# A change to a kernel

A Trainium2 kernel in raw Bass. Each change is traced through the code before it is run; then its result is given, and at the end why.

## The inputs

From the reference program:

~~~python
kernel_name = 'mk_decoder_postln_d1_seqx_r4_68b6b9'
~~~

The reference program's inputs, by name, type and shape:

~~~text
x: float32 [16, 112, 256]
ctx_1024: float32 [16, 375, 256]
L0_attn_ln0_w: float32 [256]
L0_attn_ln0_b: float32 [256]
L0_attn_ln1_w: float32 [4, 256]
L0_attn_ln1_b: float32 [4, 256]
L0_attn_ln2_w: float32 [4, 256]
L0_attn_ln2_b: float32 [4, 256]
L0_attn_time_decay: float32 [4, 256]
L0_attn_time_first: float32 [4, 256]
L0_attn_tmk: float32 [4, 256]
L0_attn_tmv: float32 [4, 256]
L0_attn_tmr: float32 [4, 256]
L0_attn_Wk: float32 [4, 256, 256]
L0_attn_Wv: float32 [4, 256, 256]
L0_attn_Wr: float32 [4, 256, 256]
L0_attn_Wo: float32 [4, 256, 256]
L0_attn_cmk: float32 [4, 256]
L0_attn_cmr: float32 [4, 256]
L0_attn_Wck: float32 [4, 1024, 256]
L0_attn_Wcv: float32 [4, 256, 1024]
L0_attn_Wcr: float32 [4, 256, 256]
L0_xattn_Wq: float32 [256, 256]
L0_xattn_bq: float32 [256]
L0_xattn_Wk: float32 [256, 256]
L0_xattn_bk: float32 [256]
L0_xattn_Wv: float32 [256, 256]
L0_xattn_bv: float32 [256]
L0_xattn_Wp: float32 [256, 256]
L0_xattn_bp: float32 [256]
L0_ffn_w_router: float32 [256, 8]
L0_ffn_w_gating: float32 [256, 8]
L0_ffn_w_gate: float32 [8, 256, 1024]
L0_ffn_w_up: float32 [8, 256, 1024]
L0_ffn_w_down: float32 [8, 1024, 256]
~~~

## The kernel

This version passes the check below. Parts that the changes do not touch are left out, as marked.

~~~python
from contextlib import ExitStack
import concourse.bass as bass
from concourse import mybir
from concourse.alu_op_type import AluOpType as ALU
FP32 = mybir.dt.float32
F32R = mybir.dt.float32r
ACT = mybir.ActivationFunctionType
AX = mybir.AxisListType
P = 128
B, T, C = 16, 112, 256
L, F = 4, 1024
CB = C // P
G = 4
GROUPS = B // G
STEPS = L * GROUPS
# ... lines 16 to 21 left out
FT = F // P
# ... lines 23 to 25 left out
S = 375
STILES = 3
ST = S // STILES
CG = 2
# ... lines 30 to 32 left out
WH = 2 * CB * FB * P + FB * C
GATE_TEMP = 0.1
N = B * T
# ... lines 36 to 61 left out
def load_context(engine, io, ct, ct_in, j):
    engine.dma_start(ct[j % 2], io["ctx_t"][:, :, j * CG * S:(j + 1) * CG * S]).then_inc(ct_in[j % 2], 16)
def rwkv_phase(nc, g, io, ctx):
    tiles = ExitStack()
    with tiles:
        def sb(name, shape, dt=FP32):
            return tiles.enter_context(nc.sbuf_tensor(name, shape, dt))
        def sem(name):
            return ctx.enter_context(nc.semaphore(name))
# ... lines 71 to 95 left out
        with nc.sbuf_tensor("mix_ck", [P, CB, G, T], FP32) as t:
            mixed["ck"] = t
        ckl = sb("ckl", [P, CB, G * T], F32R)
        with nc.sbuf_tensor("kf", [P, FT, G * T], FP32) as t:
# ... lines 100 to 103 left out
        cth = sb("cth", [T, G, C])
# ... lines 105 to 141 left out
        arg_ready, side_ready, exp_ready = sem("arg_ready"), sem("side_ready"), sem("exp_ready")
# ... lines 143 to 147 left out
        cr_done, cth_ready = sem("cr_done"), sem("cth_ready")
        cv_done, cq_done, x_done = sem("cv_done"), sem("cq_done"), sem("x_done")
# ... lines 150 to 167 left out
        def sync(sp):
            xv = io["x"].rearrange("b t c -> t b c")
            def load_x(c):
                sp.dma_start(x[:, c * G:(c + 1) * G, :], xv[:, c * G:(c + 1) * G, :]).then_inc(x_in[c], 16)
            load_x(0)
            sp.dma_start(ln0w[:], io["ln0_w"].partition_broadcast(T)).then_inc(params_in, 16)
            sp.dma_start(ln0b[:], io["ln0_b"].partition_broadcast(T)).then_inc(params_in, 16)
            sp.dma_start(prm[:, :, :, 0:NPRM_IN], io["prm"]).then_inc(params_in, 16)
# ... lines 176 to 178 left out
            def load_stage(l, name):
# ... lines 180 to 182 left out
                sp.dma_start(stage[name], io["w_" + name][l].rearrange("p b c -> p (b c)")).then_inc(stage_in[name], 16)
# ... lines 184 to 198 left out
            sp.wait_ge(wlo_ready["cv"], STEPS // GROUPS)
            sp.dma_start(g["wkv"][:], io["wkv"]).then_inc(g["wkv_in"], 16)
            load_context(sp, io, g["ct"], g["ct_in"], 0)
        def vector(dve):
# ... lines 203 to 210 left out
            def chunk(m):
                c = m % GROUPS
                return x[:, c * G:(c + 1) * G, :]
# ... lines 214 to 238 left out
            def input_stats(m):
                dve.wait_ge(x_in[m], 16)
                if m >= 2:
                    dve.wait_ge(shift_ready[0], m - 1)
                stats(0, chunk(m))
# ... lines 244 to 252 left out
            def mix1(m):
                after(difference(m))
                for name, mu in zip(("k", "v", "r"), ("tmk", "tmv", "tmr")):
                    for b in range(CB):
                        dve.scalar_tensor_tensor(mixed[name][:, b], diff[:, b], param(m, b, mu),
                                                 h[1][:, b, :, 0:T], ALU.mult, ALU.add).then_inc(mix1_ready, 1)
            def mix2(m, i, name, mu):
                for b in range(CB):
                    dve.wait_ge(past_ready, 2 * CB * m + CB * i + b + 1)
                    dve.scalar_tensor_tensor(mixed[name][:, b], h[2][:, b, :, 1:T1], param(m, b, mu),
                                             mixed[name][:, b], ALU.mult, ALU.add).then_inc(mix2_ready, 1)
# ... lines 264 to 269 left out
            def wkv_arguments(m):
# ... lines 271 to 279 left out
                dve.tensor_tensor(tokens(dp), at(pp, 0), at(pp, 1), ALU.subtract).then_inc(arg_ready, 1)
                dve.tensor_tensor(tokens(dk), at(kp, 1), at(pp, 1), ALU.subtract).then_inc(arg_ready, 1)
                for b in range(CB):
                    dve.scalar_tensor_tensor(du[:, b], kp[:, b, :, 1:T1], param(m, b, "u"),
                                             pp[:, b, :, 0:T], ALU.add, ALU.subtract).then_inc(arg_ready, 1)
# ... lines 285 to 291 left out
            def wkv_denominator(m):
                dve.wait_ge(exp_ready, 4 * m + 4)
                dve.tensor_tensor(tokens(dp), tokens(eu), at(bb, 0), ALU.add).then_inc(den_ready, 1)
            sums = {}
            def wkv_numerator(m):
                du = rw[m % 2]
                after(did(dve.tensor_tensor(tokens(dk), tokens(eu), tokens(v), ALU.mult)))
                sums[m] = did(dve.tensor_tensor(tokens(du), tokens(dk), at(aa, 0), ALU.add))
            def wkv_gated(m):
# ... lines 301 to 303 left out
                dve.scalar_tensor_tensor(du[:], th[:], 1.0, du[:], ALU.add, ALU.mult).then_inc(num_ready, 1)
            def wkv_out(m):
                dve.wait_ge(rec_ready, m + 1)
                dve.wait_ge(mix1_ready, 6 * min(m + 2, STEPS))
# ... lines 308 to 310 left out
                n = did(dve.scalar_tensor_tensor(tokens(dk), tokens(dk), 2.0, at(e1b, 1), ALU.subtract, ALU.mult))
# ... lines 312 to 315 left out
            def add_wkv(m):
                xc = chunk(m)
                dve.wait_ge(wo_done, m + 1)
                return did(dve.tensor_tensor(xc.rearrange("p (i g) c -> p i (g c)", i=2),
                                             xc.rearrange("p (i g) c -> p i (g c)", i=2), pair[0][0:T], ALU.add))
            def low_ck(m):
                dve.wait_ge(ckh_ready, m + 1)
                dve.tensor_tensor(ckl[:], mixed["ck"][:].rearrange("p b g t -> p b (g t)"), ckh[:], ALU.subtract)\
                    .then_inc(ckl_ready, 1)
            def low_kf(m, j):
                dve.wait_ge(kfh_ready, FT // 2 * m + j + 1)
                dve.tensor_tensor(kfl[j], kf[j], kfh[:, 2 * j:2 * j + 2], ALU.subtract)\
                    .then_inc(kfl_ready, 1)
            def low_weights(l, name, high, used, per):
# ... lines 330 to 332 left out
                for i in range(2):
                    half = slice(i * HALF, (i + 1) * HALF)
                    if i or l == 0:
                        ins = dve.tensor_tensor(low[name][LOW[l][i]], stage[name][:, half], high[:, half], ALU.subtract)
                ins.then_inc(wlo_ready[name], 1)
            def early_weights(l, name, count):
                tile = low[name][LOW[l][0]]
                dve.wait_ge(early_ready, count)
                did(dve.tensor_tensor(tile, stage[name][:, 0:HALF], tile, ALU.subtract))
            def gate_channel(m):
                for i in range(2):
                    g2 = slice(2 * i, 2 * i + 2)
                    if i == 0:
                        dve.wait_ge(cth_ready, m + 1)
                    dve.wait_ge(cv_done, 2 * m + i + 1)
                    dve.scalar_tensor_tensor(cth[:, g2], cth[:, g2], 1.0,
                                             pair[3][0:T, i].rearrange("p (g c) -> p g c", c=C),
                                             ALU.add, ALU.mult).then_inc(cq_done, 1)
            def add_channel(m):
                xc = chunk(m)
                for i in range(2):
                    g2 = slice(2 * i, 2 * i + 2)
                    dve.wait_ge(cq_done, 2 * m + i + 1)
                    dve.scalar_tensor_tensor(xc[:, g2], cth[:, g2], 0.5, xc[:, g2], ALU.mult, ALU.add)\
                        .then_inc(x_done, 1)
# ... lines 358 to 364 left out
            for name, mu in (("pmk", "cmk"), ("pmr", "cmr")):
                p, c = PRM[name], PRM[mu]
                dve.tensor_scalar(prm[:, :, :, p:p + 1], prm[:, :, :, c:c + 1], -1.0, 1.0, ALU.mult, ALU.add)\
                    .then_inc(w_ready, 1)
            dve.wait_ge(w_ready, 5)
            input_stats(0)
            rsqrt(0, 0)
            after(normalise(0, chunk(0)))
            dve.wait_ge(params_in, 48)
            scale_and_bias(0)
            stats(1, chunk(0))
            input_stats(1)
# ... lines 377 to 380 left out
            input_stats(2)
# ... lines 382 to 384 left out
            stats(1, chunk(1))
            rsqrt(0, 2)
            set_shift(0)
            input_stats(3)
# ... lines 389 to 398 left out
            stats(1, chunk(2))
# ... lines 400 to 406 left out
            for s in range(STEPS + 1):
                if valid(s):
                    after(add_wkv(s))
                    stats(2, chunk(s))
# ... lines 411 to 424 left out
                if s == STEPS - 1:
# ... lines 426 to 428 left out
                if valid(s) and s < STEPS - 1:
# ... lines 430 to 432 left out
                if valid(s):
                    low_ck(s)
                    if s == STEPS - 1:
# ... lines 436 to 438 left out
                    if s % GROUPS == 2 and s + GROUPS < STEPS:
                        early_weights(s // GROUPS + 1, "ck", 2 * (s // GROUPS) + 1)
                if valid(s + 3):
                    if s + 3 >= GROUPS:
                        dve.wait_ge(x_done, 2 * (s + 3 - GROUPS + 1))
                    stats(1, chunk(s + 3))
# ... lines 445 to 448 left out
                if valid(s):
                    if s % GROUPS == 0:
                        low_weights(s // GROUPS, "cv", wcvh, cv_done, 2)
                    if s % GROUPS == 3 and s + GROUPS < STEPS:
# ... lines 453 to 463 left out
        def scalar(act):
# ... lines 465 to 469 left out
            def rsqrt0(k, m):
                act.wait_ge(lnstat[k], G // 2 * (m + 1))
                act.activation(lnv[k][:], m2[k], ACT.Ln, bias=eps[0:T, :], scale=1.0 / C).then_inc(lnlog[k], 1)
                act.wait_ge(lnlog[k], m + 1)
                act.activation(y0[k][:], lnv[k][:], ACT.Exp, scale=-0.5).then_inc(lny0[k], 1)
            def norm_out(k, m, banks, w, b_):
                for b in range(CB):
                    act.wait_ge(turned[k], CB * m + b + 1)
                    act.activation(h[k][:, b, :, 1:T1], padded(banks[:, b, 0:G * T]), ACT.Identity,
                                   bias=param(m, b, b_), scale=param(m, b, w)).then_inc(h_ready[k], 1)
            def past(m, i, name, mu):
# ... lines 481 to 483 left out
                for b in range(CB):
                    act.activation(mixed[name][:, b], h[2][:, b, :, 0:T], ACT.Copy, scale=param(m, b, mu))\
                        .then_inc(past_ready, 1)
            def normalise(k, m):
# ... lines 488 to 490 left out
                for i in range(G):
                    ins = act.activation(dst[:, i, :], xc[:, i, :], ACT.Identity, bias=shift[k][:, i:i + 1],
                                         scale=rstd[k][:, i:i + 1])
                ins.then_inc(xn_ready[k], 1)
            def out(m, which, dst, done, func=ACT.Copy, scale=1.0):
                act.wait_ge(kvr_done, 3 * m + which + 1)
                act.activation(dst, pair[KVR[which]][:, :, 0:G * T].rearrange("p b (g t) -> p b g t", t=T), func,
                               scale=scale).then_inc(done, 1)
            def high_ck(m):
                act.wait_ge(mix2_ready, 4 * m + 4)
                act.activation(ckh[:], mixed["ck"][:].rearrange("p b g t -> p b (g t)"), ACT.Copy).then_inc(ckh_ready, 1)
            def hidden(m, j):
# ... lines 503 to 510 left out
                act.activation(kfh[:, 2 * j:2 * j + 2], t, ACT.Copy).then_inc(kfh_ready, 1)
            def high_weights(l, name, tile, used, per):
# ... lines 513 to 515 left out
                act.activation(tile[:], stage[name], ACT.Copy).then_inc(whi_ready[name], 1)
            def early_weights(l, name, used, per):
# ... lines 518 to 520 left out
                act.activation(low[name][LOW[l][0]], stage[name][:, 0:HALF], ACT.Copy).then_inc(early_ready, 1)
            def wkv_exp(m, what):
                act.wait_ge(arg_ready, 4 * m + (what + 1 if what < 2 else 4))
# ... lines 524 to 529 left out
                else:
                    act.activation(eu[:], rw[m % 2][:], ACT.Relu, bias=most[:], scale=-1.0).then_inc(side_ready, 1)
                    act.wait_ge(side_ready, m + 1)
                    act.activation(eu[:], eu[:], ACT.Exp, bias=most[:], scale=-1.0).then_inc(exp_ready, 1)
            def reciprocal0(m):
# ... lines 535 to 537 left out
                act.activation(rec, lnden, ACT.Exp, scale=-1.0).then_inc(rec_ready, 1)
            def gate(m):
                act.wait_ge(cr_done, m + 1)
                if m:
                    act.wait_ge(x_done, 2 * m)
                act.activation(cth[:], pair[3][0:T].rearrange("p i (g c) -> p (i g) c", c=C), ACT.Tanh,
                               scale=0.5).then_inc(cth_ready, 1)
# ... lines 545 to 584 left out
            for s in range(STEPS + 1):
# ... lines 586 to 598 left out
                if valid(s):
# ... lines 600 to 602 left out
                    if s % GROUPS == 2 and s + GROUPS < STEPS:
                        early_weights(s // GROUPS + 1, "ck", ck_done, 4)
                    high_ck(s)
                    if s == STEPS - 1:
# ... lines 607 to 615 left out
                if valid(s):
                    if s % GROUPS == 0:
                        high_weights(s // GROUPS, "cv", wcvh, cv_done, 2)
                    if s % GROUPS == 3 and s + GROUPS < STEPS:
# ... lines 620 to 641 left out
        def tensor(pe):
# ... lines 643 to 698 left out
            for s in range(-3, STEPS + 1):
# ... lines 700 to 708 left out
                if valid(m):
                    pe.wait_ge(wlo_ready["cv"], m // GROUPS + 1)
                    pe.wait_ge(cth_ready, m + 1)
# ... lines 712 to 717 left out
                if s == STEPS - 1:
# ... lines 719 to 723 left out
                if valid(m) and s < STEPS - 1:
# ... lines 725 to 756 left out
def attention_phase(nc, g, io, ctx):
    tiles = ExitStack()
    with tiles:
        def sb(name, shape, dt=FP32):
            return tiles.enter_context(nc.sbuf_tensor(name, shape, dt))
# ... lines 762 to 768 stand in the diff
        ones, onesr = sb("ones", [P, P]), sb("onesr", [P, P], F32R)
        bias = sb("bias", [P, 3, C], F32R)
        rows, rowm = sb("rows", [P, 3, C]), sb("rowm", [P, 3, C])
# ... lines 772 to 783 stand in the diff
        st = {i: sb(f"ast{i}", [T, G // 2, 6]) for i in (1, 2)}
        moments = {i: st[i][:].rearrange("p i (e n) -> p (i e) n", n=3) for i in (1, 2)}
        mean = {i: moments[i][:, :, 1] for i in (1, 2)}
        m2 = {i: moments[i][:, :, 2] for i in (1, 2)}
        lnv, y0, yy, rstd, shift = ({i: sb(f"{n}{i}", [T, G]) for i in (1, 2)}
# ... lines 789 to 797 left out
        DEN = 2 * (P + 2)
        dens = kvp[0:T, DEN:DEN + G * H]
        wkv_in, ct_in = g["wkv_in"], g["ct_in"]
        rows_set, rows_in, bv_in, w_in = sem("rows_set"), sem("rows_in"), sem("bv_in"), sem("aw_in")
# ... lines 802 to 814 stand in the diff
        q_done, qarg_ready, qexp_ready, q_ready = (sem(n) for n in ("q_done", "qarg_ready", "qexp_ready", "q_ready"))
        q_turned, qt_ready, num_done, o_ready = sem("q_turned"), sem("qt_ready"), sem("num_done"), sem("o_ready")
# ... lines 817 to 823 stand in the diff
            i, c = n % G, n // G
            return i, (c if c < GROUPS else None), (c - 1 if c else None)
        def gpsimd(pool):
            pool.wait_ge(g["wo_done"], STEPS)
# ... lines 828 to 835 left out
            m = mask[:].rearrange("p (a b) -> p a b", b=D)
            pool.wait_ge(mask_set, 1)
            pool.affine_select(out=m, in_=m, compare_op=ALU.is_ge, fill=0.0, base=0, pattern=[[-D, P // D], [0, D]],
                               channel_multiplier=1).then_inc(mask_set, 1)
# ... lines 840 to 849 stand in the diff
                sp.dma_start(rows[0:2, j, :], io[name].partition_broadcast(2)).then_inc(rows_in, 16)
            sp.dma_start(bv[:], io["bv"]).then_inc(bv_in, 16)
            for tile, name in ((wq, "wq"), (wp, "wp")):
# ... lines 853 to 872 stand in the diff
                             x[:, c * G:(c + 1) * G, :]).then_inc(g["x2_kept"], 16)
        def vector(dve):
            steps = [0]
            def did(ins):
# ... lines 877 to 881 left out
            def chunk(c):
                return x[:, c * G:(c + 1) * G, :]
# ... lines 884 to 891 left out
            def split_rows(j, n):
                r = slice(j, j + n)
                after(did(dve.tensor_copy(rowh[:, r], rows[:, r])))
                n1 = did(dve.tensor_tensor(rowl[:, r], rows[:, r], rowh[:, r], ALU.subtract))
                n2 = did(dve.tensor_scalar(rowm[:, r], rowh[:, r], ident[:, 0:1], None, ALU.mult))
                after(max(n1, n2))
                dve.scalar_tensor_tensor(bias[:, r], rowl[:, r], ident[:, 1:2], rowm[:, r], ALU.mult, ALU.add)\
                    .then_inc(bias_ready, 1)
            def output_bias():
                dve.wait_ge(pbias_done, 1)
                after(did(dve.tensor_tensor(rows[0:2, 2, :], kvp[0:2, 0:C], rows[0:2, 2, :], ALU.add)))
                split_rows(2, 1)
            def block_diagonals(s):
# ... lines 905 to 907 left out
                if s >= 2 * G:
                    dve.wait_ge(num_done, s // G - 1)
                dve.tensor_tensor(kvbd[:, o], ps[:, :, 0:P], mask[:].unsqueeze(1).broadcast_to([P, CB, P]), ALU.mult)\
                    .then_inc(bd_ready, 1)
# ... lines 912 to 924 stand in the diff
                dve.wait_ge(proj_done, s + 1)
                dve.wait_ge(v2_ready, s + 1)
                after(did(dve.tensor_reduce(top[:], ps, AX.X, ALU.max)))
                if s >= 2:
                    dve.wait_ge(kv_done, s - 1)
                dve.tensor_tensor(heads(ks), ps, spread(top), ALU.subtract).then_inc(arg_ready, 1)
            def k_normalise(s):
                ks = k[s % 2][:]
                dve.wait_ge(exp_ready, s + 1)
                after(did(dve.tensor_reduce(total[:], heads(ks), AX.X, ALU.add)))
                after(did(dve.reciprocal(rec[:], total[:])))
                dve.tensor_tensor(heads(ks), heads(ks), spread(rec), ALU.mult).then_inc(k_ready, 1)
            def stats(i, c):
                xc = chunk(c)
# ... lines 939 to 941 left out
            def rsqrt(i, c):
                dve.wait_ge(lny0[i], c + 1)
                after(did(dve.tensor_tensor(yy[i][:], y0[i][:], y0[i][:], ALU.mult)))
                after(did(dve.scalar_tensor_tensor(yy[i][:], m2[i], C * EPS, yy[i][:], ALU.add, ALU.mult)))
                after(did(dve.tensor_scalar(yy[i][:], yy[i][:], UNIT, 1.5, ALU.mult, ALU.add)))
# ... lines 947 to 956 stand in the diff
                dve.wait_ge(q_done, c + 1)
                after(did(dve.tensor_reduce(qtop[:], head_banks(qbanks), AX.X, ALU.max)))
                if c >= 2:
                    dve.wait_ge(o_turned, CB * (c - 1))
                dve.tensor_tensor(heads(qc), head_banks(qbanks), spread(qtop), ALU.subtract).then_inc(qarg_ready, 1)
            def q_normalise(c):
                qc = q[c % 2][:]
                dve.wait_ge(qexp_ready, c + 1)
                after(did(dve.tensor_reduce(qtotal[:], heads(qc), AX.X, ALU.add)))
                after(did(dve.reciprocal(qrec[:], qtotal[:])))
                dve.tensor_tensor(heads(qc), heads(qc), spread(qrec), ALU.mult).then_inc(q_ready, 1)
            def denominators(c):
                dve.wait_ge(num_done, c + 1)
                dve.reciprocal(drec[:], dens).then_inc(den_read, 1)
            def attend(c):
# ... lines 972 to 975 left out
                dve.tensor_tensor(qc, qc, num[:], ALU.add).then_inc(o_ready, 1)
            def add_attention(c):
                dve.wait_ge(pj_done, c + 1)
                dve.tensor_tensor(chunk(c), chunk(c), tiles(abanks), ALU.add).then_inc(x2_added, 1)
                dve.wait_ge(x2_added, c + 1)
                stats(2, c)
            def low_x2(c):
                cols = slice(c * G * T, (c + 1) * G * T)
                dve.wait_ge(g["xh_ready"], c + 1)
                dve.tensor_tensor(g["xl"][:, :, cols], g["x2t"][:, :, cols], g["xh"][:, :, cols], ALU.subtract)\
                    .then_inc(g["xl_ready"], 1)
            def low_weights(j):
                dve.wait_ge(g["wh_ready"], j + 1)
                dve.tensor_tensor(part(g["wl"][0], j), part(g["raw"][0], j), part(g["wh"][0], j), ALU.subtract)\
                    .then_inc(g["wl_ready"], 1)
# ... lines 991 to 1002 stand in the diff
                for n in range(B):
                    i, c1, c2 = stage(n)
                    k_arguments(n)
                    if n == 0:
                        output_bias()
# ... lines 1008 to 1021 stand in the diff
                        denominators(c2)
                    if i == 1 and c2 is not None:
                        attend(c2)
                    if i == 1 and c1 is not None:
                        q_arguments(c1)
# ... lines 1027 to 1035 left out
                block_diagonals(B - 1)
# ... lines 1037 to 1058 left out
        def scalar(act):
            def v_out(s):
                if s >= 2:
                    act.wait_ge(kv_done, s - 1)
                for tiles, first, done, ready in ((slice(0, 2), STILES + 1, v01_done, v01_ready),
                                                  (slice(2, 3), STILES, v2_done, v2_ready)):
                    act.wait_ge(done, s + 1)
                    act.activation(v[s % 2][:, tiles, :, 0:P], proj[0:ST, first:first + tiles.stop - tiles.start, :]
                                   .rearrange("p t (b c) -> p t b c", b=CB), ACT.Copy).then_inc(ready, 1)
            def rsqrt0(i, c):
                act.wait_ge(lnstat[i], G // 2 * (c + 1))
                act.activation(lnv[i][:], m2[i], ACT.Ln, bias=eps[0:T, :], scale=1.0 / C).then_inc(lnlog[i], 1)
                act.wait_ge(lnlog[i], c + 1)
                act.activation(y0[i][:], lnv[i][:], ACT.Exp, scale=-0.5).then_inc(lny0[i], 1)
            def normalise(i, c, done):
                act.wait_ge(shift_ready[i], c + 1)
                for j in range(c * G, (c + 1) * G):
                    ins = act.activation(x[:, j, :], x[:, j, :], ACT.Identity, bias=shift[i][:, j % G:j % G + 1],
                                         scale=rstd[i][:, j % G:j % G + 1])
                ins.then_inc(done, 1)
            def x2_out(c):
                act.wait_ge(g["x2_turned"], CB * (c + 1))
                act.activation(g["x2t"][:, :, c * G * T:(c + 1) * G * T], qbanks[:, :, 0:G * T], ACT.Copy)\
                    .then_inc(g["x2t_ready"], 1)
            def high_x2(c):
                cols = slice(c * G * T, (c + 1) * G * T)
                act.wait_ge(g["x2t_ready"], c + 1)
                act.activation(g["xh"][:, :, cols], g["x2t"][:, :, cols], ACT.Copy).then_inc(g["xh_ready"], 1)
            def high_weights(j):
                if j == 0:
                    act.wait_ge(g["raw_in"][0], 48)
                act.activation(part(g["wh"][0], j), part(g["raw"][0], j), ACT.Copy).then_inc(g["wh_ready"], 1)
            def high_context(s):
                c0 = (s % CG) * S
                if s % CG == 0:
                    j = s // CG
                    act.wait_ge(ct_in[j % 2], 16 * (j // 2 + 1))
# ... lines 1096 to 1101 stand in the diff
                act.activation(wkvh[:], wkv, ACT.Copy).then_inc(wkvh_ready, 1)
                high_context(0)
                high_context(1)
            def groups():
                silu, high_h, combine_exp, experts = g["expert"]["scalar"](act)
                last = GROUPS - 1
                def q_turned_out(c):
                    act.wait_ge(q_turned, CB * (c + 1))
                    act.activation(qt[c % 2][:], qbanks[:, :, 0:G * T], ACT.Copy).then_inc(qt_ready, 1)
                def o_turned_out(c):
                    act.wait_ge(o_turned, CB * (c + 1))
                    act.activation(ot[:], abanks[:, :, 0:G * T], ACT.Copy).then_inc(ot_ready, 1)
                act.wait_ge(const_set, 4)
                v_out(0)
                for n in range(B - 1):
                    i, c1, c2 = stage(n)
                    act.wait_ge(arg_ready, n + 1)
# ... lines 1119 to 1122 left out
                    if n + 2 < B:
                        high_context(n + 2)
                    if i == 0 and c1 is not None:
                        rsqrt0(1, c1)
                    if i == 3 and c2 is not None:
                        rsqrt0(2, c2)
                    if i == 3 and c1 is not None:
                        q_turned_out(c1)
                    v_out(n + 1)
                    if i == 1 and c1 is not None:
                        act.wait_ge(qarg_ready, c1 + 1)
                        act.activation(q[c1 % 2][:], q[c1 % 2][:], ACT.Exp).then_inc(qexp_ready, 1)
                    if i == 1 and c2 is not None:
                        o_turned_out(c2)
                    if i == 0 and c1 is not None:
                        normalise(1, c1, x1_ready)
                        act.wait_ge(x1_turned, CB * (c1 + 1))
                        act.activation(xt[:], qbanks[:, :, 0:G * T], ACT.Copy).then_inc(xt_ready, 1)
# ... lines 1141 to 1144 left out
                act.wait_ge(arg_ready, B)
                act.activation(k[(B - 1) % 2][:], k[(B - 1) % 2][:], ACT.Exp).then_inc(exp_ready, 1)
# ... lines 1147 to 1178 left out
        def tensor(pe):
            def add_bias(out, j, tokens):
                return pe.matmul(out, onesr[:, 0:tokens], bias[:, j, :], start=False, stop=True)
            def project(s):
                def tile(out, t, cols):
                    n = 0
                    for a, w in ((cth, wkvh), (cth, wkvl), (ctl, wkvh)):
                        for b in range(CB):
                            ins = pe.matmul(proj[0:ST, out, :], a[s % 2][:, b, t * ST:(t + 1) * ST], w[:, b, cols],
# ... lines 1188 to 1194 stand in the diff
                    pe.wait_ge(wkvl_ready, 1)
                for t in range(2):
                    ins = tile(STILES + 1 + t, t, slice(C, 2 * C))
                ins.then_inc(v01_done, 1)
                if s:
                    pe.wait_ge(v2_ready, s)
                    pe.wait_ge(arg_ready, s)
# ... lines 1202 to 1207 left out
                ins.then_inc(proj_done, 1)
# ... lines 1209 to 1220 left out
            def by_heads(c):
                for i in range(G):
                    o = (c * G + i) % (2 * G)
                    for b in range(CB):
                        qb = qt[c % 2][:, b, i * T:(i + 1) * T]
                        pe.matmul(abanks[0:T, i // 2, (i % 2) * C + b * P:(i % 2) * C + (b + 1) * P], qb,
                                  kvbd[:, o, b, :], start=True, stop=True)
                        ins = pe.matmul(dens[:, i * H + b * (H // CB):i * H + (b + 1) * (H // CB)], qb,
                                        kcm[:, o, b, :], start=True, stop=True)
                ins.then_inc(num_done, 1)
# ... lines 1231 to 1252 left out
            def keys_values(n):
                pe.wait_ge(k_ready, n + 1)
                pe.wait_ge(v01_ready, n + 1)
# ... lines 1256 to 1273 left out
            for n in range(B):
                i, c1, c2 = stage(n)
                if i == 1 and c1 is not None:
                    pe.wait_ge(xt_ready, c1 + 1)
# ... lines 1278 to 1282 left out
                if i == 3 and c1 is not None:
                    if n - 1 in TURNS:
                        pe.wait_ge(g["x2t_ready"], TURNS.index(n - 1) + 1)
                    pe.wait_ge(q_ready, c1 + 1)
                    turn(qbanks, q[c1 % 2], q_turned)
                if n + 1 < B:
# ... lines 1289 to 1291 left out
                if n == B - 1:
# ... lines 1293 to 1299 left out
                if i == 0 and c1 is not None:
                    pe.wait_ge(x1_ready, c1 + 1)
                    if c1:
                        pe.wait_ge(qt_ready, c1)
                    turn(qbanks, x[:, c1 * G:(c1 + 1) * G, :], x1_turned)
# ... lines 1305 to 1324 left out
def expert_phase(nc, g, io, ctx):
    tiles_ = ExitStack()
    with tiles_:
        def sb(name, shape, dt=FP32):
            return tiles_.enter_context(nc.sbuf_tensor(name, shape, dt))
        def sem(name):
            return ctx.enter_context(nc.semaphore(name))
# ... lines 1332 to 1392 left out
            return t % GROUPS - 1 if f == 1 and t % GROUPS else None
        def experts(engine, body):
            body(0)
            with engine.Fori(1, E - 1) as e:
# ... lines 1397 to 1403 stand in the diff
                for h in range(2):
                    sp.wait_ge(wh_ready, SPLIT_E * e - SPLIT_E + 3 * h + 3)
                    sp.wait_ge(wl_ready, SPLIT_E * e - SPLIT_E + 3 * h + 3)
                    load_half(sp, raw[h], io, e, h, raw_in[h])
            sp.wait_ge(x2_kept, 16 * GROUPS)
            sp.dma_start(xk[:], io["x2"].rearrange("(k p) c -> p k c", p=P)).then_inc(xk_in, 16)
            for c in range(GROUPS):
                k = slice(tiles(c).start, tiles(c).stop)
                sp.wait_ge(out_ready, c + 1)
                sp.dma_start(io["out"].rearrange("b t c -> (b t) c").rearrange("(k p) c -> p k c", p=P)[:, k, :],
                             acc[:, k, :]).then_inc(out_stored, 16)
            sp.wait_ge(out_stored, 16 * GROUPS)
        def vector(dve):
# ... lines 1417 to 1423 left out
            def low_weights(e, h, j):
                reached(dve, wh_ready, e * SPLIT_E + 3 * h + j + 1)
                reached(dve, down_done, e * DOWN_E + downs(h * GROUPS - GROUPS))
                dve.tensor_tensor(part(wl[h], j), part(raw[h], j), part(wh[h], j), ALU.subtract).then_inc(wl_ready, 1)
            lf = logit[:].rearrange("p w k e -> p (w k) e")
            def combine_arguments():
# ... lines 1430 to 1432 left out
                dve.tensor_tensor(lf, lf, top[:].unsqueeze(2).broadcast_to([P, 2 * TILES, E]), ALU.subtract)\
                    .then_inc(larg_ready, 1)
            def combine_weights():
                ct = cw[:].rearrange("p e k -> p k e")
                dve.wait_ge(lexp_ready, 1)
                after(did(dve.tensor_reduce(total[:], lf, AX.X, ALU.add)))
                after(did(dve.reciprocal(rec[:], total[:])))
                after(did(dve.tensor_tensor(lf, lf, rec[:].unsqueeze(2).broadcast_to([P, 2 * TILES, E]), ALU.mult)))
                after(did(dve.tensor_tensor(ct, logit[:, 0], logit[:, 1], ALU.mult)))
                after(did(dve.tensor_reduce(cws[:], ct, AX.X, ALU.add)))
                after(did(dve.tensor_scalar(cws[:], cws[:], 1e-9, None, ALU.add)))
                after(did(dve.reciprocal(cwr[:], cws[:])))
                dve.tensor_tensor(ct, ct, cwr[:].unsqueeze(2).broadcast_to([P, TILES, E]), ALU.mult)\
# ... lines 1446 to 1455 left out
            def low_h(e, n):
# ... lines 1457 to 1459 left out
                dve.tensor_tensor(hl[t % 2][:, f, 0:w], hf[f % 2][:, 0:w], hh[t % 2][:, f, 0:w], ALU.subtract)\
                    .then_inc(hl_ready, 1)
            def accumulate(e, t, start):
                for i, k in enumerate(tiles(t % GROUPS)):
# ... lines 1464 to 1470 left out
                    else:
                        if i == 0:
                            dve.wait_ge(acc_done, e * ACC_E + accs(t - GROUPS + 1))
                        ins = dve.scalar_tensor_tensor(a, ps, w, a, ALU.mult, ALU.add)
# ... lines 1475 to 1488 left out
            def final_stats(c):
# ... lines 1490 to 1493 left out
                after(did(dve.tensor_tensor(xc, xc, acc[:, k.start:k.stop, :], ALU.add)))
# ... lines 1495 to 1502 left out
            def final_scale(c):
# ... lines 1504 to 1506 left out
                after(did(dve.scalar_tensor_tensor(yy[:, k], mv[:, k, 1], EPS, yy[:, k], ALU.add, ALU.mult)))
                after(did(dve.tensor_scalar(yy[:, k], yy[:, k], -0.5, 1.5, ALU.mult, ALU.add)))
# ... lines 1509 to 1524 left out
        def scalar(act):
            def high_weights(e, h, j):
# ... lines 1527 to 1529 left out
                act.activation(part(wh[h], j), part(raw[h], j), ACT.Copy).then_inc(wh_ready, 1)
            def high_h(e, n):
# ... lines 1532 to 1536 left out
                act.activation(hh[t % 2][:, f, 0:w], hf[f % 2][:, 0:w], ACT.Copy).then_inc(hh_ready, 1)
# ... lines 1538 to 1556 left out
            def rsqrt0(c):
# ... lines 1558 to 1561 left out
                act.activation(y0[:, k], lnv[:, k], ACT.Exp, scale=-0.5).then_inc(lny0, 1)
            def final_norm(c):
                act.wait_ge(shift_ready, c + 1)
                for k in tiles(c):
                    ins = act.activation(acc[:, k, :], xk[:, k, :], ACT.Identity, bias=shift[:, k:k + 1],
                                         scale=rstd[:, k:k + 1])
# ... lines 1568 to 1580 left out
        def tensor(pe):
            def gate_up(e, t, f):
# ... lines 1583 to 1590 left out
                if ahead and n == 0:
                    pe.wait_ge(g["v01_ready"], B)
                reached(pe, hf_ready, e * HID_E + n - 1)
                for k, w0 in ((0, GATE), (1, UP)):
                    if ahead and k:
                        if n:
                            pe.wait_ge(sil_ready, n)
                        else:
                            pe.wait_ge(g["karg_ready"], B)
# ... lines 1600 to 1638 left out
def build(nc, io):
    with ExitStack() as ctx:
        g = {
            "x": ctx.enter_context(nc.sbuf_tensor("x", [T, B, C], FP32)),
            "ident": ctx.enter_context(nc.sbuf_tensor("ident", [P, P], FP32)),
            "raw": [], "spare": [],
            "ct_in": [ctx.enter_context(nc.semaphore(f"ct_in{i}")) for i in range(2)],
            "wkv_in": ctx.enter_context(nc.semaphore("wkv_in")),
            "raw_in": [ctx.enter_context(nc.semaphore(f"raw_in{i}")) for i in range(2)],
            "x2_kept": ctx.enter_context(nc.semaphore("x2_kept")),
# ... lines 1649 to 1651 left out
        for i in range(2):
            with nc.sbuf_tensor(f"raw{i}", [P, WH], FP32) as t:
                g["raw"].append(t)
            ctx.enter_context(nc.sbuf_tensor(f"staged{i}", [P, CB * F], FP32))
            g["spare"].append(ctx.enter_context(nc.sbuf_tensor(f"spare{i}", [P, WH - CB * F], F32R)))
        g["stage"] = {"ck": g["raw"][0][:, 0:CB * F], "cv": g["raw"][1][:, 0:CB * F]}
        cols = CB * CG * S
        g["ct"] = [g["raw"][1][:, 0:cols].rearrange("p (b n) -> p b n", b=CB)]
        g["wkv"] = g["raw"][1][:, cols:cols + CB * 2 * C].rearrange("p (b n) -> p b n", b=CB)
        phases = ExitStack()
        rwkv = rwkv_phase(nc, g, io, phases)
        g["xh"], g["xl"] = (ctx.enter_context(nc.sbuf_tensor(n, [P, CB, N], F32R)) for n in ("xh", "xl"))
        g["wh"], g["wl"] = ([ctx.enter_context(nc.sbuf_tensor(n, [P, WH], F32R))] for n in ("wh0", "wl0"))
        g["acc"] = ctx.enter_context(nc.sbuf_tensor("acc", [P, TILES, C], FP32))
        g["x2t"] = g["acc"][:].rearrange("p k c -> p (k c)").rearrange("p (b n) -> p b n", b=CB)
        g["wrt"] = ctx.enter_context(nc.sbuf_tensor("wrt", [P, CB, 2 * E], FP32))
        g["logit"] = ctx.enter_context(nc.sbuf_tensor("logit", [P, 2, TILES, E], FP32))
        attention = g["attention"] = attention_phase(nc, g, io, phases)
        expert = g["expert"] = expert_phase(nc, g, io, phases)
# ... lines 1671 to 1692 left out
def lay_out(inputs):
# ... lines 1694 to 1704 left out
    out["ctx_t"] = np.ascontiguousarray(a["ctx_1024"].reshape(B * S, CB, P).transpose(2, 1, 0))
# ... lines 1706 to 1714 left out
def kernel(**inputs):
# ... lines 1716 to 1719 left out
    io = {n: nc.dram_tensor(f"in_{n}", a.shape, mybir.dt.from_np(a.dtype), kind="ExternalInput").ap()
          for n, a in arrays.items()}
    io["x2"] = nc.dram_tensor("x2_kept", (N, C), FP32, kind="Internal").ap()
    io["out"] = nc.dram_tensor("out_x", (B, T, C), FP32, kind="ExternalOutput").ap()
    build(nc, io)
    r = run_bass_kernel_spmd(nc, [{f"in_{n}": a for n, a in arrays.items()}], core_ids=[0])
    return r.results[0]["out_x"]
~~~

## The check

Each version is built for the chip and then run in the instruction-level simulator with its race detector on. The run must end, and the outputs must be finite and agree with the reference within bounds. A version can fail by a data race, a semaphore race, a deadlock, NaN or inf, wrong values, a read of memory that it has not written, or a refusal by the build. The simulator fills memory that was never written with NaN and refuses most reads of bytes that still belong to an earlier tile. The race detector takes semaphore waits and drains, with what follows from them, as order. Queue order serves between TensorE's matmuls and transposes, except in the row-tile case below; on another engine it does not order a compute instruction's write after an earlier compute instruction's read, whatever the distance. It also counts as data races, when nothing orders them, two engines on one PSUM bank and 32-partition quadrant, reads included; two matmuls from different row tiles of one tiling mode into one bank and quadrant; and two Pool instructions in which different Q7 cores both read or both write the same 16 partitions, the cores being counted from each operand's start partition. A wait on an engine's compute instruction covers its earlier compute instructions. Most reads of SBUF or PSUM bytes last written under another tensor's name are refused, padding included.

## Change 1, to the kernel above

~~~diff
--- before.py
+++ after.py
@@ -762,7 +762,7 @@
         def sem(name):
             return ctx.enter_context(nc.semaphore(name))
         x, ident = g["x"], g["ident"]
-        xin = [sb(f"xin{i}", [T, G, C]) for i in range(2)]
+        kvbd = sb("kvbd", [P, 2 * G, CB, P])
         q = [sb(f"q{i}", [T, G, C]) for i in range(2)]
         num = sb("num", [T, G, C])
         wkv, mask = g["wkv"], sb("mask", [P, P])
@@ -772,12 +772,15 @@
         rowh, rowl = (sb(n, [P, 3, C], F32R) for n in ("rowh", "rowl"))
         bv = sb("bv", [P, CB, 2])
         ct = g["ct"] + [sb("ct1", [P, CB, CG * S])[:]]
-        cth, ctl = ([sb(f"{n}{i}", [P, CB, S + 1], F32R) for i in range(2)] for n in ("ach", "acl"))
+        cth, ctl, ctlf = [sb(f"ach{i}", [P, CB, S + 1], F32R) for i in range(2)], [], []
+        for i in range(2):
+            with nc.sbuf_tensor(f"aclf{i}", [P, CB, S + 1], FP32) as t:
+                ctlf.append(t)
+            ctl.append(sb(f"acl{i}", [P, CB, S + 1], F32R))
         wkvh, wkvl = sb("wkvh", [P, CB, 2 * C], F32R), sb("wkvl", [P, CB, 2 * C], F32R)
         k = [sb(f"k{i}", [ST, STILES, C]) for i in range(2)]
         v = [sb(f"v{i}", [ST, STILES, CB, P + 1]) for i in range(2)]
         top, total, rec = (sb(n, [ST, STILES * H]) for n in ("top", "total", "rec"))
-        kvbd = sb("kvbd", [P, 2 * G, CB, P])
         kcm = sb("kcm", [P, 2 * G, CB, P // D])
         wq, wp = sb("wq", [P, CB, C]), sb("wp", [P, CB, C])
         eps = sb("eps3", [P, 1])
@@ -802,13 +805,13 @@
         const_set, mask_set = sem("aconst_set"), sem("mask_set")
         bias_ready, pbias_done = sem("bias_ready"), sem("pbias_done")
         wkvh_ready, wkvl_ready = sem("wkvh_ready"), sem("wkvl_ready")
-        cth_ready, ctl_ready = sem("acth_ready"), sem("actl_ready")
+        cth_ready, minus_ready = sem("acth_ready"), sem("minus_ready")
+        ctl_in = [sem(f"actl_in{i}") for i in range(2)]
         v01_done, v2_done, proj_done, kv_done = sem("v01_done"), sem("v2_done"), sem("proj_done"), sem("kv_done")
         v01_ready, v2_ready, den_read = sem("v01_ready"), sem("v2_ready"), sem("den_read")
         arg_ready, exp_ready, k_ready = sem("karg_ready"), sem("kexp_ready"), sem("k_ready")
         bd_ready = sem("bd_ready")
-        xin_in = [sem(f"xin_in{i}") for i in range(2)]
-        sum_done = sem("sum_done")
+        sum_in = [sem(f"sum_in{i}") for i in range(2)]
         lnstat, lnlog, lny0, shift_ready = ({i: sem(f"{n}{i}") for i in (1, 2)}
                                             for n in ("alnstat", "alnlog", "alny0", "ashift_ready"))
         x1_ready, x1_turned, xt_ready = sem("x1_ready"), sem("x1_turned"), sem("xt_ready")
@@ -817,7 +820,7 @@
         o_turned, ot_ready = sem("o_turned"), sem("ot_ready")
         pj_done, x2_added, x2_ready = sem("pj_done"), sem("x2_added"), sem("x2_ready")
         dve_step = sem("adve_step")
-        g["sum_done"], g["v01_ready"], g["karg_ready"] = sum_done, v01_ready, arg_ready
+        g["num_done"], g["v01_ready"], g["karg_ready"] = num_done, v01_ready, arg_ready
         TURNS = (2 * G + 2, 3 * G + 2)
         SPLITS = (G + 2, 2 * G, 2 * G + 2)
         def stage(n):
@@ -840,10 +843,27 @@
             pool.wait_ge(mask_set, 2)
             pool.affine_select(out=m, in_=m, compare_op=ALU.is_ge, fill=0.0, base=D - 1,
                                pattern=[[D, P // D], [0, D]], channel_multiplier=-1).then_inc(mask_set, 1)
+            xv = io["x"].rearrange("b t c -> t b c")
+            def add_context(s):
+                pool.wait_ge(minus_ready, s + 1)
+                if s >= 2:
+                    pool.wait_ge(ctl_in[s % 2], 16 * (s // 2))
+                pool.dma_start(ctlf[s % 2][:, :, 0:S], io["ctx_t"][:, :, s * S:(s + 1) * S],
+                               accum_op=ALU.add).then_inc(ctl_in[s % 2], 16)
+            def add_input(c):
+                if c >= 2:
+                    pool.wait_ge(sum_in[c % 2], 16 * (c // 2))
+                pool.dma_start(x[:, c * G:(c + 1) * G, :], xv[:, c * G:(c + 1) * G, :], accum_op=ALU.add)\
+                    .then_inc(sum_in[c % 2], 16)
+            add_context(0)
+            add_context(1)
+            pool.wait_ge(g["x_done"], 2 * STEPS)
+            add_input(0)
+            for s in range(2, B):
+                add_context(s)
+                if s % 2 == 0 and s // 2 < GROUPS:
+                    add_input(s // 2)
         def sync(sp):
-            xv = io["x"].rearrange("b t c -> t b c")
-            def load_x(c):
-                sp.dma_start(xin[c % 2][:], xv[:, c * G:(c + 1) * G, :]).then_inc(xin_in[c % 2], 16)
             sp.wait_ge(g["wo_done"], STEPS)
             sp.wait_ge(rows_set, 2)
             for j, name in enumerate(("bk", "bq", "bp")):
@@ -853,20 +873,14 @@
                 sp.dma_start(tile[:], io[name]).then_inc(w_in, 16)
             load_context(sp, io, ct, ct_in, 1)
             sp.wait_ge(g["x_done"], 2 * STEPS)
-            load_x(0)
-            load_x(1)
             sp.dma_start(g["wrt"][:], io["wrt"]).then_inc(g["wrt_in"], 16)
             load_half(sp, g["raw"][0], io, 0, 0, g["raw_in"][0])
             for j in range(2, B // CG):
-                sp.wait_ge(ctl_ready, CG * (j - 1))
+                sp.wait_ge(cth_ready, CG * (j - 1))
                 load_context(sp, io, ct, ct_in, j)
-                if j * CG % G == 0 and j * CG // G >= 2:
-                    c = j * CG // G
-                    sp.wait_ge(sum_done, c - 1)
-                    load_x(c)
             for c in range(GROUPS):
                 if c == 2:
-                    sp.wait_ge(ctl_ready, B - CG)
+                    sp.wait_ge(cth_ready, B - CG)
                     load_half(sp, g["raw"][1], io, 0, 1, g["raw_in"][1])
                 sp.wait_ge(x2_ready, c + 1)
                 sp.dma_start(io["x2"].rearrange("(s t) c -> t s c", t=T)[:, c * G:(c + 1) * G, :],
@@ -912,13 +926,6 @@
                 dve.tensor_tensor(kcm[:, o], ps[:, :, P:P + 1].broadcast_to([P, CB, P // D]),
                                   mask[:, 0:P:D].unsqueeze(1).broadcast_to([P, CB, P // D]), ALU.mult)\
                     .then_inc(bd_ready, 1)
-            def low_context(s):
-                c0 = (s % CG) * S
-                dve.wait_ge(cth_ready, s + 1)
-                if s >= 2:
-                    dve.wait_ge(proj_done, s - 1)
-                dve.tensor_tensor(ctl[s % 2][:, :, 0:S], ct[s // CG % 2][:, :, c0:c0 + S], cth[s % 2][:, :, 0:S],
-                                  ALU.subtract).then_inc(ctl_ready, 1)
             def k_arguments(s):
                 ks = k[s % 2][:]
                 ps = heads(proj[0:ST, 0:STILES, :])
@@ -947,10 +954,8 @@
                 after(did(dve.tensor_tensor(rstd[i][:], yy[i][:], y0[i][:], ALU.mult)))
                 dve.scalar_tensor_tensor(shift[i][:], mean[i], -1.0, rstd[i][:], ALU.mult, ALU.mult)\
                     .then_inc(shift_ready[i], 1)
-            def add_input(c):
-                dve.wait_ge(xin_in[c % 2], 16 * (c // 2 + 1))
-                dve.tensor_tensor(chunk(c), chunk(c), xin[c % 2][:], ALU.add).then_inc(sum_done, 1)
-                dve.wait_ge(sum_done, c + 1)
+            def input_stats(c):
+                dve.wait_ge(sum_in[c % 2], 16 * (c // 2 + 1))
                 stats(1, c)
             def q_arguments(c):
                 qc = q[c % 2][:]
@@ -991,12 +996,10 @@
             def begin():
                 dve.wait_ge(wkvh_ready, 1)
                 dve.tensor_tensor(wkvl[:], wkv, wkvh[:], ALU.subtract).then_inc(wkvl_ready, 1)
-                low_context(0)
                 dve.wait_ge(const_set, 4)
                 after(did(dve.tensor_copy(onesr[:], ones[:])))
                 dve.wait_ge(rows_in, 48)
                 split_rows(0, 2)
-                low_context(1)
             def groups():
                 times_up, low_h, combine_arguments, combine_weights, experts = g["expert"]["vector"](dve)
                 dve.wait_ge(mask_set, 3)
@@ -1008,14 +1011,12 @@
                     if n:
                         block_diagonals(n - 1)
                     if i == 0 and c1 is not None:
-                        add_input(c1)
+                        input_stats(c1)
                     if i == 2 and c1 is not None:
                         q_normalise(c1)
                     if i == 3 and c2 is not None:
                         add_attention(c2)
                     k_normalise(n)
-                    if n + 2 < B:
-                        low_context(n + 2)
                     if i == 0 and c1 is not None:
                         rsqrt(1, c1)
                     if i == 0 and c2 is not None:
@@ -1096,6 +1097,8 @@
                 if s >= 2:
                     act.wait_ge(proj_done, s - 1)
                 act.activation(cth[s % 2][:, :, 0:S], ct[s // CG % 2][:, :, c0:c0 + S], ACT.Copy).then_inc(cth_ready, 1)
+                act.wait_ge(cth_ready, s + 1)
+                act.activation(ctl[s % 2][:, :, 0:S], cth[s % 2][:, :, 0:S], ACT.Copy, scale=-1.0).then_inc(minus_ready, 1)
             def begin():
                 act.wait_ge(g["wo_done"], STEPS)
                 act.wait_ge(wkv_in, 16)
@@ -1188,7 +1191,7 @@
                                             start=n == 0, stop=n == 3 * CB - 1 and cols.start > 0)
                             n += 1
                     return ins if cols.start else add_bias(proj[0:ST, out, :], 0, ST)
-                pe.wait_ge(ctl_ready, s + 1)
+                pe.wait_ge(ctl_in[s % 2], 16 * (s // 2 + 1))
                 if s:
                     pe.wait_ge(v01_ready, s)
                 else:
@@ -1397,7 +1400,7 @@
                 body(e)
             body(E - 1)
         def gpsimd(pool):
-            pool.wait_ge(g["sum_done"], GROUPS)
+            pool.wait_ge(g["num_done"], GROUPS)
             pool.memset(eps[:], EPS).then_inc(eps_set, 1)
         def sync(sp):
             with sp.Fori(1, E) as e:
~~~

### Trace

1. The hunks, in order.
 - Allocation: `xin0/1` go and `kvbd` takes their place; `kvbd` leaves its place before `kcm`.
 - Context tiles: `ctlf[i]` is allocated as `aclf{i}` FP32 inside a `with` that closes, then `acl{i}` F32R of the same shape follows.
 - Semaphores: `ctl_ready`, `xin_in` and `sum_done` go; `minus_ready`, `ctl_in[2]` and `sum_in[2]` arrive. `g["num_done"]` replaces `g["sum_done"]`.
 - Pool: `add_context` and `add_input`, both accumulating DMAs, are added.
 - SP: the x loads go; the context reloads and the `raw[1]` load wait on `cth_ready`.
 - DVE: `low_context` goes; `add_input` becomes `input_stats`.
 - ACT: `high_context` adds a copy of `-cth` into `ctl`.
 - PE: `project` waits on `ctl_in[s % 2]`.
 - Expert Pool: it waits on `num_done`.

2. Sizes. `xin` was 2*4*256*4 = 8192 B per partition. `kvbd` is 8*2*128*4 = 8192 B. Tiles from `q` through the context tiles keep their offsets, provided `acl{i}` takes the bytes that `aclf{i}` gave back. Each is 2*376*4 = 3008 B, and this is the idiom by which `mix_ck` and `ckl` share bytes for the in-place `low_ck`. Tiles after the old `kvbd` (`kcm`, `wq`, `wp`, `eps3` and the tiles after them) move down 8192 B. Total space does not grow.

3. Do the moved `wq`/`wp` land on rwkv tiles still in use? SP loads them after `sp.wait_ge(g["wo_done"], STEPS)`, while the channel mix of the last step still runs. The rwkv layout is partly in left-out lines (71 to 95, 100 to 141), so the overlap cannot be formed. It stays open and carries no verdict. `kvbd` itself is written only by `block_diagonals`, after the first keys and values.

4. Engine and dtype of the accumulating DMA. It is issued from Pool, which the Trainium skill on DMA engines gives as the only issuer that may accumulate. `io["ctx_t"]` and `ctlf` are both FP32, so there is no cast. Partitions come from dim 0 and columns 0:375 stay within 376. The destination names each element once. The operand is legal by what is stated.

5. Order for context slot 0, s = 0. ACT writes `cth[0]`, increments `cth_ready` to 1, waits for 1, writes `-cth` into `ctl[0]`, and increments `minus_ready` to 1. Pool: `pool.wait_ge(minus_ready, s + 1)` passes at 1, and the DMA adds the context. PE: `pe.wait_ge(ctl_in[s % 2], 16 * (s // 2 + 1))` needs 16. At s = 2, ACT waits `proj_done >= 1`, which follows PE's reads of slot 0; the rewrite of `ctl[0]` is ordered. `minus_ready` reaches 3 and Pool waits `ctl_in[0] >= 16`; PE needs 32. At s = 15, Pool waits `ctl_in[1] >= 112` and PE needs 128, the eighth increment. Each slot has one DMA in flight, so partial increments cannot mix. The question of an unordered accumulate against ACT's write closes with the `minus_ready` wait.

6. Which name do those bytes carry? ACT writes through `act.activation(ctl[s % 2][:, :, 0:S], ...)`, whose tensor is `acl0`. The next access is `pool.dma_start(ctlf[s % 2][:, :, 0:S], ..., accum_op=ALU.add)`, whose tensor is `aclf0`. The Trainium skill on DMA engines says an accumulate reads its destination and writes it later. So the DMA reads, as `aclf0`, bytes last written as `acl0`. The check refuses most reads of bytes last written under another tensor's name.

7. Might the simulator not count an accumulate's destination as a named read? Then the DMA may leave the bytes written as `aclf0`. PE next runs `for a, w in ((cth, wkvh), (cth, wkvl), (ctl, wkvh))` with `a[s % 2][:, b, t * ST:(t + 1) * ST]`, and `ctl[0]` is `acl0`. That read covers columns 0 to 374, exactly those that would then be last written as `aclf0`. No write under `acl0` lies between, because `project(0)` waits for `ctl_in[0] >= 16` and ACT's next write of `ctl[0]` waits `proj_done >= 1`. If so, one of the two reads meets the rule on every schedule.

8. Does the older sharing idiom have the same crossing? `low_ck` reads `mixed["ck"]`, written under `mix_ck` by `mix2`, and writes `ckl`; the F32R tile's contents come from a write under its own name. `low_kf` reads `kf` and writes `kfl` likewise. The removed `low_context` read `ct` and `cth` and wrote `ctl`. In those, names cross only between input and output of one instruction. Here a value written under one name is read under the other, so the printed idiom gives no cover.

9. The x accumulate. `add_input(0)` follows `pool.wait_ge(g["x_done"], 2 * STEPS)`, so DVE's last `add_channel` is complete. It uses tensor `x` throughout, so no name changes. For c = 1, 2, 3 the issue comes at s = 2, 4, 6. `sum_in[0]` goes 16, 32 and `sum_in[1]` the same; `input_stats(c)` needs 16*(c//2 + 1), which matches. DVE and ACT touch chunk c only after that wait. This closes.

10. Is there a cycle? Pool's `add_context(s)` for s >= 2 waits for ACT, which waits `proj_done >= s - 1`, which needs `ctl_in` of s - 2, already issued. `add_context(0)` and `(1)` precede the x_done wait, and `add_input(1)` is issued right after `add_context(2)`, long before stage n = 8 wants chunk 1. `high_context(n + 2)` comes after the exp of n. No cycle appears.

11. SP reloads. For j = 2 SP waits `cth_ready >= 2`; ACT's reads of contexts 0 and 1 are done, and ACT is now the only reader of `ct`. The second ACT copy reads `cth`, not `ct`. Before `load_half` into `raw[1]`, `cth_ready >= 14` is needed. DVE's read of `wkv` in that region is covered: context 13 in ACT waits `proj_done >= 12`, and PE's projection waited `wkvl_ready`. The removed DVE wait is thus replaced by a chain.

12. The expert Pool waits `num_done >= GROUPS`, which PE increments once per group in `by_heads`; 4 is reached. Where `eps` lies against live tiles is in left-out lines, so nothing is claimed.

13. Weighing. The semaphore counts and the x path hold. The relocation of `wq`/`wp` is undecided. The certain fault is the split between `acl{i}` and `aclf{i}`: first met by the accumulate of context 0. The forecast is a refused read of bytes held under another tensor's name.

Verdict before the run: it reads memory that it has not written, or goes out of bounds (chance of passing: 10 in 100).

### Result

The version read memory that it had not written, or went out of bounds.

~~~text
RuntimeError: Attempt to read data for sbuf tensor aclf0 (id: 99) accessed memory that's potentially conflicting with
  - acl0 (line 761, 
~~~

## Trying a fix

Steps 6 and 7 found this fault: the message's `aclf0` is the accumulate's destination `ctlf[0]`, and `acl0` is the name ACT wrote through `ctl[0]`; the rest of the message is cut. Step 8's idiom supplies the missing crossing: one in-place DVE copy from `ctlf` to `ctl`.

~~~diff
--- before.py
+++ after.py
@@ -807,4 +807,5 @@
         wkvh_ready, wkvl_ready = sem("wkvh_ready"), sem("wkvl_ready")
         cth_ready, minus_ready = sem("acth_ready"), sem("minus_ready")
+        ctl_ready = sem("actl_ready")
         ctl_in = [sem(f"actl_in{i}") for i in range(2)]
         v01_done, v2_done, proj_done, kv_done = sem("v01_done"), sem("v2_done"), sem("proj_done"), sem("kv_done")
@@ -927,4 +928,7 @@
                                   mask[:, 0:P:D].unsqueeze(1).broadcast_to([P, CB, P // D]), ALU.mult)\
                     .then_inc(bd_ready, 1)
+            def round_context(s):
+                dve.wait_ge(ctl_in[s % 2], 16 * (s // 2 + 1))
+                dve.tensor_copy(ctl[s % 2][:, :, 0:S], ctlf[s % 2][:, :, 0:S]).then_inc(ctl_ready, 1)
             def k_arguments(s):
                 ks = k[s % 2][:]
@@ -997,8 +1001,10 @@
                 dve.wait_ge(wkvh_ready, 1)
                 dve.tensor_tensor(wkvl[:], wkv, wkvh[:], ALU.subtract).then_inc(wkvl_ready, 1)
+                round_context(0)
                 dve.wait_ge(const_set, 4)
                 after(did(dve.tensor_copy(onesr[:], ones[:])))
                 dve.wait_ge(rows_in, 48)
                 split_rows(0, 2)
+                round_context(1)
             def groups():
                 times_up, low_h, combine_arguments, combine_weights, experts = g["expert"]["vector"](dve)
@@ -1018,4 +1024,6 @@
                         add_attention(c2)
                     k_normalise(n)
+                    if n + 2 < B:
+                        round_context(n + 2)
                     if i == 0 and c1 is not None:
                         rsqrt(1, c1)
@@ -1099,5 +1107,5 @@
                 act.activation(cth[s % 2][:, :, 0:S], ct[s // CG % 2][:, :, c0:c0 + S], ACT.Copy).then_inc(cth_ready, 1)
                 act.wait_ge(cth_ready, s + 1)
-                act.activation(ctl[s % 2][:, :, 0:S], cth[s % 2][:, :, 0:S], ACT.Copy, scale=-1.0).then_inc(minus_ready, 1)
+                act.activation(ctlf[s % 2][:, :, 0:S], cth[s % 2][:, :, 0:S], ACT.Copy, scale=-1.0).then_inc(minus_ready, 1)
             def begin():
                 act.wait_ge(g["wo_done"], STEPS)
@@ -1192,5 +1200,5 @@
                             n += 1
                     return ins if cols.start else add_bias(proj[0:ST, out, :], 0, ST)
-                pe.wait_ge(ctl_in[s % 2], 16 * (s // 2 + 1))
+                pe.wait_ge(ctl_ready, s + 1)
                 if s:
                     pe.wait_ge(v01_ready, s)
~~~

ACT and the DMA now use `aclf`, DVE's copy writes the same bytes as `acl`, and PE waits for that copy. ACT's rewrite follows PE through `proj_done`. The copies stand where `low_context` stood; `ctl_ready` reaches 16. Space is unchanged, with one more semaphore. The risks are a left-out Pool wait that stalls DVE in `begin`, and step 3's open move of `wq` and `wp`, which the first fault may have hidden. Chance of passing: 66 in 100.

The patched version passed the check.

The pass bears out the crossing named in the cause, and the patch cures it: each read of the shared bytes now uses the name of their last write. The risks the forecast named, a stall in left-out Pool lines and the moved `wq` and `wp`, did not show. Given up is part of the change: DVE again runs one instruction per context, and `project` waits for it. The patched version was not run on a chip.

## Why change 1 failed

The deciding rule is the check's own: most reads of bytes last written under another tensor's name are refused. The run shows that it counts an accumulate's destination as such a read. Before the change, the low part was written by DVE and read by PE under one name, `acl{i}`, with no read in between.

Only the checker objects to the name. A name places nothing in memory, and `minus_ready` and `ctl_in` order the write, the accumulate and the matmul. No chip run is shown.

The trace in hindsight. The forecast was right, by the right cause, and step 6 decided it. Step 10 is false in "long before stage n = 8 wants chunk 1": `input_stats(c1)` runs at i == 0, and n = 4 gives c1 = 1, so chunk 1 is wanted at n = 4. Its conclusion stands, since `add_context(2)` needs `high_context(2)`, issued at n = 0, and `ctl_in[0]` at 16, which `add_context(0)` supplies. Step 7's later read by the matmul was not run. Steps 3 and 12 met left-out lines. The patched version keeps the same moves of `kvbd`, `wq` and `wp`, the x accumulate and the change's semaphores, so the simulator found no fault in them.

To carry over. When a DMA gains `accum_op`, count its destination as a read, and check that those bytes were last written under the same tensor name, above all where a closed `with` lets two tensors share them.
